# A change to a kernel

A Trainium2 kernel in Tile. Each change is traced through the code before it is run; then its result is given, and at the end why.

## The inputs

The reference program's inputs, by name, type and shape:

~~~text
x: float32 [4, 56, 56, 96]
L0_conv_norm_w: float32 [96]
L0_conv_norm_b: float32 [96]
L0_conv_in_w: float32 [384, 96]
L0_conv_out_w: float32 [96, 192]
L0_conv_ssm_dtw: float32 [4, 192, 12]
L0_conv_ssm_dtb: float32 [4, 192]
L0_conv_ssm_xw: float32 [4, 44, 192]
L0_conv_ssm_Alog: float32 [4, 192, 16]
L0_conv_ssm_D: float32 [4, 192]
L0_conv_dir_w: float32 [4]
L0_conv_norm2_w: float32 [96]
L0_conv_norm2_b: float32 [96]
L0_conv_ffn_w1: float32 [384, 96]
L0_conv_ffn_b1: float32 [384]
L0_conv_ffn_w2: float32 [96, 384]
L0_conv_ffn_b2: float32 [96]
L1_conv_dw_w: float32 [96, 1, 3, 3]
L1_conv_dw_b: float32 [96]
L1_conv_bn1_g: float32 [96]
L1_conv_bn1_b: float32 [96]
L1_conv_bn1_m: float32 [96]
L1_conv_bn1_v: float32 [96]
L1_conv_pw_w: float32 [96, 96]
L1_conv_pw_b: float32 [96]
L1_conv_bn2_g: float32 [96]
L1_conv_bn2_b: float32 [96]
L1_conv_bn2_m: float32 [96]
L1_conv_bn2_v: float32 [96]
L1_conv_ln_g: float32 [96]
L1_conv_ln_b: float32 [96]
L1_conv_in_proj_w: float32 [384, 96]
L1_conv_conv_w: float32 [192, 1, 3, 3]
L1_conv_conv_b: float32 [192]
L1_conv_x_proj_w: float32 [4, 38, 192]
L1_conv_dt_w: float32 [4, 192, 6]
L1_conv_dt_b: float32 [4, 192]
L1_conv_A_logs: float32 [768, 16]
L1_conv_Ds: float32 [768]
L1_conv_out_norm_g: float32 [192]
L1_conv_out_norm_b: float32 [192]
L1_conv_out_proj_w: float32 [96, 192]
L1_conv_fus_w: float32 [96, 192]
L1_conv_fus_b: float32 [96]
L1_conv_fus_ln_g: float32 [96]
L1_conv_fus_ln_b: float32 [96]
L2_attn_Wqkv: float32 [96, 288]
L2_attn_bqkv: float32 [288]
L2_attn_Wff: float32 [96, 96]
L2_attn_bff: float32 [96]
L2_ffn_W1: float32 [384, 96]
L2_ffn_b1: float32 [384]
L2_ffn_W2: float32 [96, 384]
L2_ffn_b2: float32 [96]
L3_attn_Wqkv: float32 [96, 288]
L3_attn_bqkv: float32 [288]
L3_attn_Wff: float32 [96, 96]
L3_attn_bff: float32 [96]
L3_ffn_W1: float32 [384, 96]
L3_ffn_b1: float32 [384]
L3_ffn_W2: float32 [96, 384]
L3_ffn_b2: float32 [96]
~~~

## The kernel

This version passes the check below. Parts that the changes do not touch are left out, as marked.

~~~python
from contextlib import ExitStack
from itertools import chain
import numpy as np
import concourse.bass as bass
import concourse.tile as tile
from concourse import mybir
from concourse._compat import with_exitstack
from concourse.masks import make_identity
F32 = mybir.dt.float32
F16 = mybir.dt.float16
BF16 = mybir.dt.bfloat16
F8 = mybir.dt.float8e5
# ... lines 13 to 16 left out
HS = 56
L = HS * HS
C = 96
DI = 192
NS = 16
NE = 2
NG = 3
NQ = 4
NT = 112
CW = 448
CR = CW // HS
NCW = L // CW
# ... lines 29 to 39 stand in the diff
    def __init__(self, rows):
        self.rows, self.parts, self.at, self.n = rows, [], {}, 0
    def add(self, name, a):
        a = np.asarray(a)
        a = a.reshape(a.shape[0], -1)
        if a.shape[0] < self.rows:
            a = np.concatenate([a, np.zeros((self.rows - a.shape[0], a.shape[1]), a.dtype)], 0)
        self.at[name] = (self.n, a.shape[1])
        self.parts.append(a)
        self.n += a.shape[1]
    def array(self):
        return np.ascontiguousarray(np.concatenate(self.parts, 1))
# ... lines 52 to 54 left out
def lay_out(i):
    i = {k: np.asarray(v) for k, v in i.items()}
    c96, c128, w96, w128, q96, q128 = Cols(C), Cols(128), Cols(C), Cols(128), Cols(C), Cols(128)
    p0, p1 = "L0_conv_", "L1_conv_"
    for n in ("norm_w", "norm_b", "norm2_w", "norm2_b", "ffn_b2"):
        c96.add("0" + n, i[p0 + n][:, None])
    for n in (
        "dw_b bn1_g bn1_b bn1_m bn1_v pw_b bn2_g bn2_b bn2_m bn2_v ln_g ln_b fus_b fus_ln_g fus_ln_b"
    ).split():
        c96.add("1" + n, i[p1 + n][:, None])
    c96.add("1dw_w", i[p1 + "dw_w"].reshape(C, 9))
    for l in "23":
        c96.add(l + "bq", i[f"L{l}_attn_bqkv"][:C, None])
        c96.add(l + "bff", i[f"L{l}_attn_bff"][:, None])
        c96.add(l + "b2", i[f"L{l}_ffn_b2"][:, None])
        c128.add(l + "b1", i[f"L{l}_ffn_b1"].reshape(3, 128).T)
    scan = (
        (i[p0 + "ssm_xw"], i[p0 + "ssm_dtw"], i[p0 + "ssm_dtb"], i[p0 + "ssm_Alog"], i[p0 + "ssm_D"]),
        (
            i[p1 + "x_proj_w"],
            i[p1 + "dt_w"],
            i[p1 + "dt_b"],
# ... lines 77 to 80 left out
    wd = np.zeros((2, 4, 128, WD), np.float32)
    for l, (xw, dw, db, al, dd) in enumerate(scan):
        r = RANK[l]
        for k in range(4):
# ... lines 85 to 89 left out
            wt = np.zeros((128, C), np.float32)
            for e in range(NE):
                wt[64 * e + 32 : 64 * e + 32 + r] = dw[k].T[:, C * e : C * e + C]
            bias = np.zeros((128, NE), np.float32)
# ... lines 94 to 104 left out
    ):
        c128.add(n + "a", v[:128])
        c128.add(n + "b", v[128:])
    w96.add("0in", _in_blocks(i[p0 + "in_w"].T))
    w96.add("1in", _in_blocks(i[p1 + "in_proj_w"].T))
    w96.add("0w1", i[p0 + "ffn_w1"].T)
# ... lines 111 to 119 left out
    for l in "23":
        w96.add(l + "qkv", i[f"L{l}_attn_Wqkv"])
        w96.add(l + "ff", i[f"L{l}_attn_Wff"])
        q96.add(l + "w1", i[f"L{l}_ffn_W1"].T)
        q128.add(l + "w2", i[f"L{l}_ffn_W2"].T.reshape(3, 128, C).transpose(1, 0, 2))
    bqkv = np.stack([i[f"L{l}_attn_bqkv"] for l in "23"])
    cols = {"c96": c96, "c128": c128, "w96": w96, "w128": w128, "q96": q96, "q128": q128}
    arrays = {"x": np.ascontiguousarray(i["x"]).reshape(NB, L, C), "bqkv": bqkv, "wd": wd}
    arrays.update({k: v.array() for k, v in cols.items()})
    return arrays, {k: v.at for k, v in cols.items()}
class Net:
    def __init__(self, ctx, tc, aps, at, out):
        self.tc, self.nc, self.aps, self.at, self.out = tc, tc.nc, aps, at, out
        pool = lambda name, **kw: ctx.enter_context(tc.tile_pool(name=name, **kw))
        self.const = pool("const", bufs=1)
        self.big = pool("big", bufs=1)
        self.psum = pool("psum", bufs=1, space=bass.MemoryType.PSUM)
        self.dram = pool("dram", bufs=1, space=bass.MemoryType.DRAM)
        self.setup()
        self.dg = None
        self.U = [self.big.tile([C, L], F32, name=f"U{e}") for e in range(NE)]
        self.Y = [self.big.tile([C, L], F32, name=f"Y{e}") for e in range(NE)]
        self.sp = pool("scan", bufs=2)
        self.wp = pool("work", bufs=2)
        d = lambda name, *shape: [self.dram.tile(list(shape), F32, name=f"{name}{i}") for i in range(NB)]
# ... lines 145 to 151 stand in the diff
        a, n = self.at[group][name]
        return self.tiles[group][:, a : a + n]
    def fold(self, name, w, g=None):
        nc = self.nc
        n = w.shape[1]
        o = self.const.tile([C, n], F32, name=name)
        if g is not None:
            nc.vector.tensor_scalar_mul(o, w, g)
            w = o
        ps = self.ps()
        nc.tensor.matmul(ps[:C, :n], self.avg96, w, start=True, stop=True)
        nc.vector.tensor_tensor(o, w, ps[:C, :n], ALU.subtract)
        return o
    def fold_bias(self, name, w, b, extra=None):
        nc = self.nc
        o = self.const.tile([128, 3], F32, name=name)
        ps = self.ps()
        for m in range(3):
            nc.tensor.matmul(ps[:, m : m + 1], w[:, 128 * m : 128 * m + 128], b, start=True, stop=True)
        if extra is None:
# ... lines 172 to 175 left out
    def small(self, name, rows, cols, *terms):
        nc = self.nc
        o = self.const.tile([rows, cols], F32, name=name)
        ps = self.ps()
        for i, (a, b) in enumerate(terms):
            nc.tensor.matmul(ps[:rows, :cols], a, b, start=i == 0, stop=i == len(terms) - 1)
        nc.vector.tensor_copy(o, ps[:rows, :cols])
        return o
    def setup(self):
        nc, tc, const = self.nc, self.tc, self.const
        par = self.par
        self.tiles = {}
        for g in ("c96", "c128", "w128"):
            t = const.tile(list(self.aps[g].shape), F32, name=g)
            nc.scalar.dma_start(t, self.aps[g])
            self.tiles[g] = t
        self.qkv = const.tile([C + 1, 2, 3 * C], F32, name="qkv")
        for n in range(2):
            nc.scalar.dma_start(self.qkv[C : C + 1, n, :], self.aps["bqkv"][n : n + 1, :])
        self.ident = const.tile([128, 128], F32, name="ident")
# ... lines 196 to 204 left out
        self.avg96 = const.tile([C, C], F32, name="avg96")
        nc.vector.memset(self.avg96, 1.0 / C)
        self.cen96 = const.tile([C, C], F32, name="cen96")
        nc.vector.tensor_tensor(self.cen96, self.ident[:C, :C], self.avg96, ALU.subtract)
        self.avg192 = const.tile([128, 1], F32, name="avg192")
# ... lines 210 to 216 left out
        self.eps = {}
        for e in (1e-5, 1e-6):
            self.eps[e] = const.tile([128, 1], F32, name=f"eps{int(1e6 * e + 0.5)}")
# ... lines 220 to 239 left out
        self.cscale = const.tile([128, 4], F32, name="cscale")
        nc.vector.memset(self.cscale, 1.0)
        nc.vector.tensor_copy(self.cscale[:NS], w[:NS])
        self.skip = []
# ... lines 244 to 256 left out
        for n, bias in (("bn1", "1dw_b"), ("bn2", "1pw_b")):
# ... lines 258 to 261 left out
            nc.vector.tensor_tensor(s, s, par("c96", f"1{n}_g"), ALU.mult)
            nc.vector.tensor_tensor(t, par("c96", bias), par("c96", f"1{n}_m"), ALU.subtract)
            nc.vector.tensor_tensor(t, t, s, ALU.mult)
            nc.vector.tensor_tensor(t, t, par("c96", f"1{n}_b"), ALU.add)
            bn[n] = (s, t)
        self.bn1 = bn["bn1"]
        self.w1q = const.tile([C, 2, 3, 128], F8, name="w1q")
        self.w2q = const.tile([128, 2, 3, C], F8, name="w2q")
        self.b1q = const.tile([128, 2, 3], F32, name="b1q")
        self.b2q = const.tile([C, 2], F32, name="b2q")
        with tc.tile_pool(name="stage", bufs=1) as st:
# ... lines 273 to 278 left out
            for n, l in enumerate("23"):
                t = st.tile([128, 3], F8, name="b1s")
                nc.vector.tensor_copy(t, par("c128", l + "b1"), saturate=False)
                nc.vector.tensor_copy(self.b1q[:, n, :], t)
                t = st.tile([C, 1], F8, name="b2s")
                nc.vector.tensor_copy(t, par("c96", l + "b2"), saturate=False)
                nc.vector.tensor_copy(self.b2q[:, n : n + 1], t)
            t = st.tile(list(self.aps["w96"].shape), F32, name="w96")
            nc.scalar.dma_start(t, self.aps["w96"])
            self.tiles["w96"] = t
            c96 = lambda n: par("c96", n)
            self.in_w = [
                self.fold("in0", par("w96", "0in"), c96("0norm_w")),
                self.fold("in1", par("w96", "1in"), c96("1ln_g")),
            ]
            self.in_b = [
                self.fold_bias("inb0", par("w96", "0in"), c96("0norm_b")),
                self.fold_bias("inb1", par("w96", "1in"), c96("1ln_b")),
            ]
            self.w1 = self.fold("w1", par("w96", "0w1"), c96("0norm2_w"))
            self.b1 = self.fold_bias("b1", par("w96", "0w1"), c96("0norm2_b"), par("c128", "0b1"))
            self.wff = const.tile([C, 2, C], F32, name="wff")
            self.wqt = const.tile([C, 2, C], F32, name="wqt")
            for n, l in enumerate("23"):
                f = st.tile([C, 3 * C], F32, name="qkvf")
                w = par("w96", l + "qkv")
                ps = self.ps()
                nc.tensor.matmul(ps[:C, : 3 * C], self.avg96, w, start=True, stop=True)
                nc.vector.tensor_tensor(self.qkv[:C, n], w, ps[:C, : 3 * C], ALU.subtract)
                ps = self.ps()
                nc.tensor.transpose(ps[:C, :C], self.qkv[:C, n, :C], self.ident[:C, :C])
                nc.vector.tensor_copy(self.wqt[:, n], ps[:C, :C])
                nc.vector.tensor_copy(self.wff[:, n], par("w96", l + "ff"))
            s2, t2 = bn["bn2"]
            t = st.tile([C, C], F32, name="pws")
            nc.vector.tensor_scalar_mul(t, par("w96", "1pw"), s2)
            self.wc = self.small("wc", C, C, (t, par("w96", "1fa")))
            self.bf = self.small("bf", C, 1, (par("w96", "1fa"), t2))
            nc.vector.tensor_tensor(self.bf, self.bf, c96("1fus_b"), ALU.add)
            out = par("w96", "1out")
            self.wyg, self.wyb = [], []
            for n, s in (("a", slice(0, 128)), ("b", slice(128, DI))):
                rows = s.stop - s.start
                y = self.small("wy" + n, rows, C, (out[:, s], par("w96", "1fb")))
                for l, p in ((self.wyg, "1g"), (self.wyb, "1b")):
                    t = const.tile([rows, C], F32, name="w" + p + n)
                    nc.vector.tensor_scalar_mul(t, y, par("c128", p + n)[:rows])
                    l.append(t)
# ... lines 327 to 406 stand in the diff
        return ps
    def scans(self):
        nc, sp = self.nc, self.sp
        chunks = []
        for l in range(2):
            for i in range(NB):
                for n, (orient, rev) in enumerate(ORDER):
                    for step in range(NCS):
                        ch = Step()
                        ch.l, ch.i, ch.orient, ch.rev, ch.step = l, i, orient, rev, step
                        ch.k = 2 * orient + rev if l == 0 else orient + 2 * rev
                        ch.c = NCS - 1 - step if rev else step
# ... lines 419 to 440 stand in the diff
            b = self.spread_b(ch, q)
            v = sp.tile([128, NG, CS], F32, name="v", bufs=3)
            ahead = NQ * e + q not in OWN
            if ahead:
                nc.gpsimd.tensor_tensor(v[:, 2], ch.du[e][:, 2], ch.cb[q][:, 1], ALU.mult)
            return b, v, ahead
        nxt = begin(0)
        das = [decay(0, g) for g in range(NG)]
# ... lines 449 to 480 stand in the diff
                if g == 2 and ch.step < NCS - 1:
# ... lines 482 to 497 stand in the diff
            self.y = self.psum.tile([128, 512], F32, tag="y", name="y", bufs=1)[:, :CS]
        for n, g in enumerate((0, 1, 2, 2)):
            nc.tensor.matmul(
                self.y[32 * n : 32 * n + 32], self.four, hc[:, g], start=q == 0 or n == 3, stop=n == 3,
# ... lines 502 to 524 stand in the diff
        blocks = [slice(q * NT, (q + 1) * NT) for q in range(4)]
# ... lines 526 to 560 stand in the diff
        return t
    def diagonals(self, *weights):
        t = self.wp.tile([128, 9, 192], F32, name="dg", bufs=1)
        out, n = [], 0
        for w in weights:
            p = w.shape[0]
# ... lines 567 to 572 stand in the diff
    def conv(self, diag, win, lo, *parts):
        taps = [4, 0, 1, 2, 3, 5, 6, 7, 8]
        for n, tap in enumerate(taps):
            dy, dx = tap // 3 - 1, tap % 3 - 1
            x0, x1 = max(0, -dx), min(HS, HS - dx)
            for ps, r0, rows in parts:
                o = ps.rearrange("p (a b) -> p a b", b=HS)
                a, e = max(r0, -dy), min(r0 + rows, HS - dy)
                self.nc.tensor.matmul(
# ... lines 582 to 589 stand in the diff
        self.nc.sync.dma_start(
# ... lines 591 to 617 stand in the diff
        w2 = par("w128", "0w2").rearrange("p (m c) -> p m c", m=3)
        def part(c):
            s = slice(c * CW, (c + 1) * CW)
# ... lines 621 to 774 stand in the diff
                    return
# ... lines 776 to 809 stand in the diff
        else:
            nc.vector.tensor_tensor(self.g, self.g, ps, ALU.add)
    def attention(self, n):
        nc = self.nc
        m = C + 1
        def step(rows, *terms):
            ps = self.ps()[:rows, :C]
            nc.tensor.matmul(ps, *terms, start=True, stop=True)
# ... lines 818 to 872 stand in the diff
    shape, dtype = inputs["x"].shape, inputs["x"].dtype
    data, at = lay_out(inputs)
    nc = _bacc.Bacc("TRN2", target_bir_lowering=False, num_devices=1)
    arrays, aps = {}, {}
    for name, a in data.items():
        arrays[f"in_{name}_dram"] = a
        aps[name] = nc.dram_tensor(
            f"in_{name}_dram", a.shape, mybir.dt.from_np(a.dtype), kind="ExternalInput"
        ).ap()
    out = nc.dram_tensor("out_0_dram", (NB, L, C), mybir.dt.from_np(dtype), kind="ExternalOutput").ap()
    with tile.TileContext(nc) as tc:
        tile_net(tc, aps, at, out)
    r = _run(nc, [arrays], core_ids=[0])
    return r.results[0]["out_0_dram"].reshape(shape)
~~~

## The check

Each version is built for the chip and then run in the instruction-level simulator with its race detector on. The run must end, and the outputs must be finite and agree with the reference within bounds. A version can fail by a data race, a semaphore race, a deadlock, NaN or inf, wrong values, a read of memory that it has not written, or a refusal by the build. The simulator fills memory that was never written with NaN and refuses most reads of bytes that still belong to an earlier tile. Tile gives a tile its slot at its first write; tiles of one tag take their slots in the order in which the code first writes them, while other ready work may be reordered; a deadlock over slots is found when the kernel is built.

## Change 1, to the kernel above

~~~diff
--- before.py
+++ after.py
@@ -29,11 +29,13 @@
 CS = 448
 NCS = L // CS
 RANK = (12, 6)
-NW = 10
-NWIN = 2
-UNITS = 4 * NCS * NE * NG * NQ
-OWN = (5, 6)
-LAST = NE * NG * NQ
+NW = 14
+NWIN = 3
+OWN = (4, 5)
+FULL = 4 * NCS * NE * NQ - 13
+TURNS = (150, 150, 150, 150, 150, 220, 220, 220)
+BANKS = 2
+DEPTH = 3
 ORDER = ((0, 0), (0, 1), (1, 0), (1, 1))
 WD = NE * 128 + C + NE + NE * NQ * NG
 class Cols:
@@ -145,7 +147,7 @@
         self.xd, self.xrd = d("x", C, L), d("xr", C, L)
         self.ud, self.zd, self.yd, self.md = d("u", DI, L), d("z", DI, L), d("y", DI, L), d("m", DI, L)
     def ps(self):
-        return self.psum.tile([128, 512], F32, tag="ps", name="ps", bufs=3)
+        return self.psum.tile([128, 512], F32, tag="ps", name="ps", bufs=BANKS)
     def w(self, rows=128):
         return self.wp.tile([128, CW], F32, tag="w", name="w", bufs=NW)[:rows]
     def par(self, group, name):
@@ -327,80 +329,118 @@
     def in_order(self, a, orient, lo, n):
         a = a.rearrange("p (h w) -> p w h" if orient else "p (h w) -> p h w", w=HS)
         return a[:, lo // HS : (lo + n) // HS, :]
+    def pp(self):
+        return self.psum.tile([128, 512], F32, tag="pp", name="pp", bufs=1)[:, :CS]
     def project_step(self, ch):
+        ch.ps = self.pp()
+        for e in range(NE):
+            self.nc.tensor.matmul(
+                ch.ps.rearrange("p (a b) -> p a b", b=HS), ch.par.wx[:, e],
+                self.in_order(self.U[e], ch.orient, ch.c * CS, CS), start=e == 0, stop=e == NE - 1,
+            )
+    def parameters(self, ch):
         nc, sp = self.nc, self.sp
-        l, i, k = ch.l, ch.i, ch.k
         if ch.first:
             for n in range(4):
                 a = slice(n * L // 4, (n + 1) * L // 4)
                 for e in range(NE):
-                    nc.sync.dma_start(self.U[e][:, a], self.ud[i][C * e : C * e + C, a])
+                    nc.sync.dma_start(self.U[e][:, a], self.ud[ch.i][C * e : C * e + C, a])
         if ch.step == 0:
+            self.p = p = Step()
             wd = sp.tile([128, WD], F32, name="wd")
-            nc.sync.dma_start(wd, self.aps["wd"][l, k])
+            nc.sync.dma_start(wd, self.aps["wd"][ch.l, ch.k])
             a = NE * 128
-            self.wx = wd[:C, :a].rearrange("p (e m) -> p e m", e=NE)
-            self.wt = wd[:, a : a + C]
+            p.wx = wd[:C, :a].rearrange("p (e m) -> p e m", e=NE)
+            p.wt = wd[:, a : a + C]
             a += C
-            self.dtb = wd[:C, a : a + NE]
-            na = sp.tile([128, NE, NQ, NG], F32, name="na")
-            nc.scalar.activation(na.rearrange("p e q g -> p (e q g)"), wd[:, a + NE :], AF.Exp)
-            nc.gpsimd.tensor_scalar_mul(na, na, -1.0)
-            self.na = na
-            self.carry = sp.tile([128, NE, NQ, NG], F32, name="carry")
-        ch.na, ch.carry, ch.wt, ch.dtb = self.na, self.carry, self.wt, self.dtb
-        ps = self.ps()[:, :CS]
-        for e in range(NE):
-            nc.tensor.matmul(
-                ps.rearrange("p (a b) -> p a b", b=HS), self.wx[:, e],
-                self.in_order(self.U[e], ch.orient, ch.c * CS, CS), start=e == 0, stop=e == NE - 1,
-            )
+            p.dtb = wd[:C, a : a + NE]
+            p.alog = wd[:, a + NE :]
+            p.na = sp.tile([128, NE, NQ, NG], F32, name="na")
+            p.carry = sp.tile([128, NE, NQ, NG], F32, name="carry")
+        ch.par = self.p
+    def rows(self, ch):
+        nc, sp, p = self.nc, self.sp, ch.par
+        if ch.step == 0:
+            na = p.na.rearrange("p e q g -> p (e q g)")
+            nc.scalar.activation(na, p.alog, AF.Exp)
+            nc.vector.tensor_scalar_mul(na, na, -1.0)
         ch.cf = sp.tile([128, CS], F32, name="cf")
-        if l == 0:
-            nc.scalar.activation(ch.cf, ps, AF.Copy, scale=self.cscale[:, k : k + 1])
+        if ch.l == 0:
+            nc.scalar.activation(ch.cf, ch.ps, AF.Copy, scale=self.cscale[:, ch.k : ch.k + 1])
         else:
-            nc.scalar.copy(ch.cf, ps)
+            nc.scalar.copy(ch.cf, ch.ps)
+    def step_sizes(self, ch):
+        nc = self.nc
         ch.cd = self.dram.tile([2 * NS, CS], F32, tag="cd", name="cd", bufs=3)
         nc.sync.dma_start(ch.cd, ch.cf[: 2 * NS])
-    def step_sizes(self, ch):
-        nc, sp = self.nc, self.sp
-        r = RANK[ch.l]
-        ch.dtc, ch.dd = [], []
-        ps = [self.ps()[:C, :CS] for e in range(NE)]
+        self.step_size(ch, 0)
+    def step_size(self, ch, e):
+        rows = slice(64 * e + 32, 64 * e + 32 + RANK[ch.l])
+        ch.ps = self.pp()[:C]
+        self.nc.tensor.matmul(ch.ps, ch.par.wt[rows], ch.cf[rows], start=True, stop=True)
+    def softplus(self, ch):
         for e in range(NE):
-            rows = slice(64 * e + 32, 64 * e + 32 + r)
-            nc.tensor.matmul(ps[e], ch.wt[rows], ch.cf[rows], start=True, stop=True)
-        for e in range(NE):
-            dt = sp.tile([C, CS], F32, name="dtc")
-            nc.scalar.activation(dt, ps[e], AF.Softplus, bias=ch.dtb[:, e : e + 1])
-            d = self.dram.tile([2, C, CS], F32, tag="dd", name="dd", bufs=4)
-            nc.sync.dma_start(d[0], dt)
+            if e:
+                self.step_size(ch, e)
+            dt = self.sp.tile([C, CS], F32, name="dtc")
+            self.nc.scalar.activation(dt, ch.ps, AF.Softplus, bias=ch.par.dtb[:, e : e + 1])
             ch.dtc.append(dt)
-            ch.dd.append(d)
     def times_u(self, ch, e):
-        nc = self.nc
         du = self.sp.tile([C, CS], F32, name="duc")
-        nc.gpsimd.tensor_tensor(
+        self.nc.gpsimd.tensor_tensor(
             du.rearrange("p (a b) -> p a b", b=HS),
             ch.dtc[e].rearrange("p (a b) -> p a b", b=HS),
             self.in_order(self.U[e], ch.orient, ch.c * CS, CS),
             ALU.mult,
         )
-        nc.sync.dma_start(ch.dd[e][1], du)
-    def spread(self, ch, e):
-        for n, l in ((0, ch.dt), (1, ch.du)):
-            t = self.sp.tile([128, NG, CS], F32, name="dt" if n == 0 else "du")
-            for s in range(4):
-                self.nc.sync.dma_start(
-                    t[32 * s : 32 * s + 32], ch.dd[e][n].rearrange("(g d) t -> d g t", d=32)
-                )
-            l.append(t)
+        ch.duc.append(du)
+    def park(self, l, t):
+        d = self.dram.tile([C, CS], F32, tag="dd", name="dd", bufs=8)
+        self.nc.sync.dma_start(d, t)
+        l.append(d)
+    def spread(self, l, d, name):
+        t = self.sp.tile([128, NG, CS], F32, name=name)
+        for s in range(4):
+            self.nc.sync.dma_start(t[32 * s : 32 * s + 32], d.rearrange("(g d) t -> d g t", d=32))
+        l.append(t)
     def fetch(self, ch, q):
         t = self.sp.tile([128, 2, CS], F32, name="cb", bufs=6)
         rows = ch.cd.rearrange("(k n) t -> n k t", k=2)
         for s in range(4):
             self.nc.sync.dma_start(t[32 * s : 32 * s + 32], rows[q + 4 * s].partition_broadcast(32))
         ch.cb.append(t)
+    def prepare(self, ch, follow, r):
+        if r == 0:
+            self.spread(ch.du, ch.dud[1], "du")
+            self.spread(ch.dt, ch.dtd[1], "dt")
+            self.fetch(ch, 3)
+        if follow is None:
+            return
+        if r == 0:
+            self.rows(follow)
+        elif r == 1:
+            self.step_sizes(follow)
+        elif r == 2:
+            self.softplus(follow)
+        elif r == 3:
+            self.times_u(follow, 0)
+            for e in range(NE):
+                self.park(follow.dtd, follow.dtc[e])
+        elif r == 4:
+            self.times_u(follow, 1)
+            self.park(follow.dud, follow.duc[0])
+            self.spread(follow.dt, follow.dtd[0], "dt")
+        elif r == 5:
+            self.park(follow.dud, follow.duc[1])
+            self.spread(follow.du, follow.dud[0], "du")
+        if r > 4:
+            self.fetch(follow, r - 5)
+    def prepare_ahead(self, far, r):
+        if far is not None:
+            if r == 5:
+                self.parameters(far)
+            elif r == 7:
+                self.project_step(far)
     def spread_b(self, ch, q):
         ps = self.psum.tile([128, 512], F32, tag="b", name="b", bufs=1)[:, :CS]
         self.nc.tensor.matmul(ps, self.sel[:, q], ch.cf, start=True, stop=True)
@@ -419,22 +459,23 @@
                         ch.first = n == 0 and step == 0
                         ch.skip = n == 0
                         ch.last = n == 3 and step == NCS - 1
-                        ch.dt, ch.du, ch.cb = [], [], []
+                        for n_ in ("dt", "du", "cb", "dtc", "duc", "dtd", "dud"):
+                            setattr(ch, n_, [])
                         chunks.append(ch)
-        ch = chunks[0]
-        self.project_step(ch)
-        self.step_sizes(ch)
-        self.times_u(ch, 0)
-        self.spread(ch, 0)
-        self.times_u(ch, 1)
-        for q in range(3):
-            self.fetch(ch, q)
+        first, second = chunks[:2]
+        self.parameters(first)
+        self.project_step(first)
+        for r in range(8):
+            self.prepare(Step(), first, r) if r else self.rows(first)
+        self.parameters(second)
+        self.project_step(second)
         rounds = [(ch, e, q) for ch in chunks for e in range(NE) for q in range(NQ)]
         nexts = dict(zip(chunks, chunks[1:]))
+        afters = dict(zip(chunks, chunks[2:]))
         def decay(n, g):
             ch, e, q = rounds[n]
             da = self.psum.tile([128, 512], F32, tag="da", name="da", bufs=3)[:, :CS]
-            nc.scalar.activation(da, ch.dt[e][:, g], AF.Exp, scale=ch.na[:, e, q, g : g + 1])
+            nc.scalar.activation(da, ch.dt[e][:, g], AF.Exp, scale=ch.par.na[:, e, q, g : g + 1])
             return da
         def begin(n):
             ch, e, q = rounds[n]
@@ -449,32 +490,24 @@
         late = None
         for n, (ch, e, q) in enumerate(rounds):
             r = NQ * e + q
-            follow = nexts.get(ch)
-            if r == 0:
-                self.spread(ch, 1)
-                self.fetch(ch, 3)
-            if follow is not None:
-                if r == 3:
-                    self.project_step(follow)
-                elif r == 4:
-                    self.step_sizes(follow)
-                    self.times_u(follow, 0)
-                elif r == 5:
-                    self.spread(follow, 0)
-                    self.times_u(follow, 1)
-                if r > 4:
-                    self.fetch(follow, r - 5)
             way = slice(None, None, -1) if ch.rev else slice(None)
             end = 0 if ch.rev else CS - 1
             b, v, ahead = nxt
-            at = ch.carry[:, e, q]
+            at = ch.par.carry[:, e, q]
             for g in range(2 if ahead else 3):
                 nc.vector.tensor_tensor(v[:, g], ch.du[e][:, g], b, ALU.mult)
             more = n + 1 < len(rounds)
             if more:
                 nxt = begin(n + 1)
+            self.prepare(ch, nexts.get(ch), r)
+            yield "C", n, r
+            self.prepare_ahead(afters.get(ch), r)
+            if late is not None and late[2] == 0 and n > 1:
+                self.keep_sums(*rounds[n - 2])
             for g in range(NG):
                 da, das[g] = das[g], None
+                if g == 2:
+                    yield "F", n, r
                 nc.vector.tensor_tensor_scan(
                     v[:, g, way], da[:, way], v[:, g, way], at[:, g : g + 1] if ch.step else 0.0, ALU.mult, ALU.add
                 )
@@ -482,16 +515,14 @@
                     nc.scalar.copy(at.unsqueeze(2), v[:, :, end : end + 1])
                 if more:
                     das[g] = decay(n + 1, g)
-                if g < 2:
-                    yield ch
             hc = sp.tile([128, NG, CS], F32, name="hc")
             nc.gpsimd.tensor_tensor(hc, v, ch.cb[q][:, 0].unsqueeze(1).to_broadcast([128, NG, CS]), ALU.mult)
             if late is not None:
                 self.add_up(*late)
             late = (ch, e, q, hc)
-            yield ch
         self.add_up(*late)
-        yield None
+        self.keep_sums(ch, e, q)
+        yield "C", len(rounds), 0
     def add_up(self, ch, e, q, hc):
         nc = self.nc
         if q == 0:
@@ -502,23 +533,22 @@
             )
         if q < NQ - 1:
             return
+        o = self.y[:C].rearrange("p (a b) -> p a b", b=HS)
+        a, w = (self.U[e], self.skip[ch.l][:, e]) if ch.skip else (self.Y[e], self.ident[:C, :C])
+        nc.tensor.matmul(o, w, self.in_order(a, ch.orient, ch.c * CS, CS), start=False, stop=True)
+    def keep_sums(self, ch, e, q):
         y = self.in_order(self.Y[e], ch.orient, ch.c * CS, CS)
-        o = self.y[:C].rearrange("p (a b) -> p a b", b=HS)
-        if ch.skip:
-            u = self.in_order(self.U[e], ch.orient, ch.c * CS, CS)
-            nc.tensor.matmul(o, self.skip[ch.l][:, e], u, start=False, stop=True)
-        else:
-            nc.tensor.matmul(o, self.ident[:C, :C], y, start=False, stop=True)
-        nc.scalar.copy(y, o)
+        self.nc.scalar.copy(y, self.y[:C].rearrange("p (a b) -> p a b", b=HS))
         if ch.last:
-            nc.sync.dma_start(self.yd[ch.i][C * e : C * e + C], self.Y[e])
+            self.nc.sync.dma_start(self.yd[ch.i][C * e : C * e + C], self.Y[e])
     def factor(self, x):
-        nc = self.nc
-        xc = self.ps()
-        nc.tensor.matmul(xc[:C, :CW], self.cen96, x, start=True, stop=True)
-        sq = self.w(C)
-        nc.scalar.activation(sq, xc[:C, :CW], AF.Square)
-        return sq, xc[:C, :CW]
+        xc = self.ps()[:C, :CW]
+        self.nc.tensor.matmul(xc, self.cen96, x, start=True, stop=True)
+        return xc
+    def squares(self, xc):
+        sq = self.w(xc.shape[0])
+        self.nc.scalar.activation(sq, xc, AF.Square)
+        return sq
     def spread_factor(self, eps, *terms):
         nc = self.nc
         ps = self.ps()
@@ -526,35 +556,51 @@
         for q, b in enumerate(blocks):
             for n, (sq, avg) in enumerate(terms):
                 nc.tensor.matmul(ps[:NT, q : q + 1], sq[:, b], avg, start=n == 0, stop=n == len(terms) - 1)
-        rs = self.wp.tile([NT, 4], F32, name="rs", bufs=2)
+        yield "F0"
+        rs = self.wp.tile([NT, 4], F32, name="rs", bufs=6)
         nc.scalar.activation(rs, ps[:NT, :4], AF.Identity, bias=self.eps[eps][:NT])
         nc.gpsimd.tensor_tensor(rs, rs, self.power[:NT], ALU.pow)
+        yield "C1"
         ps = self.ps()[:C, :CW]
         for q, b in enumerate(blocks):
             nc.tensor.matmul(
                 ps[:, b], rs[:, q : q + 1].to_broadcast([NT, C]), self.ident[:NT, :NT], start=True, stop=True
             )
         return ps
+    def normed(self, eps, x, held, out=None):
+        xc = self.factor(x)
+        yield "F0"
+        sq = self.squares(xc)
+        yield "C1"
+        f = yield from self.spread_factor(eps, (sq, self.avg96[:, :1]))
+        yield f"C{held}"
+        out = self.w(C) if out is None else out
+        self.nc.vector.tensor_tensor(out, x, f, ALU.mult)
+        return out
     def project(self, l, i, xr, s):
         nc = self.nc
         b = self.in_b[l]
         d = (self.ud, self.md)[l][i]
-        tiles = []
-        for m in range(3):
-            ps = self.ps()[:, :CW]
-            nc.tensor.matmul(ps, self.in_w[l][:, 128 * m : 128 * m + 128], xr, start=True, stop=True)
-            t = self.w()
-            if m == 0:
-                nc.scalar.activation(t, ps, AF.Identity, bias=b[:, 0:1])
-                nc.sync.dma_start(d[:128, s], t)
-            elif m == 1:
-                nc.scalar.activation(t, ps, AF.Silu, bias=b[:, 1:2])
-                nc.sync.dma_start(self.zd[i][:128, s], t)
-            else:
-                nc.scalar.activation(t[64:], ps[64:], AF.Silu, bias=b[64:, 2:3])
-                nc.sync.dma_start(self.zd[i][128:, s], t[64:])
-                nc.scalar.activation(t[:64], ps[:64], AF.Identity, bias=b[:64, 2:3])
-                nc.sync.dma_start(d[128:, s], t[:64])
+        yield "C2"
+        ps = []
+        for m in (1, 2):
+            ps.append(self.ps()[:, :CW])
+            nc.tensor.matmul(ps[-1], self.in_w[l][:, 128 * m : 128 * m + 128], xr, start=True, stop=True)
+        yield "C1"
+        t = [self.w(), self.w()]
+        nc.scalar.activation(t[0], ps[0], AF.Silu, bias=b[:, 1:2])
+        nc.scalar.activation(t[1][64:], ps[1][64:], AF.Silu, bias=b[64:, 2:3])
+        nc.scalar.activation(t[1][:64], ps[1][:64], AF.Identity, bias=b[:64, 2:3])
+        p = self.ps()[:, :CW]
+        nc.tensor.matmul(p, self.in_w[l][:, :128], xr, start=True, stop=True)
+        yield "F0"
+        nc.sync.dma_start(self.zd[i][:128, s], t[0])
+        nc.sync.dma_start(self.zd[i][128:, s], t[1][64:])
+        nc.sync.dma_start(d[128:, s], t[1][:64])
+        t = self.w()
+        nc.scalar.activation(t, p, AF.Identity, bias=b[:, 0:1])
+        yield "C0"
+        nc.sync.dma_start(d[:128, s], t)
     def get(self, d, rows, s):
         t = self.w(rows)
         self.nc.sync.dma_start(t, d[:, s])
@@ -567,6 +613,7 @@
             d = t[:p, :, n : n + p]
             for tap in range(9):
                 self.nc.gpsimd.tensor_scalar_mul(d[:, tap], self.ident[:p, :p], w[:, tap : tap + 1])
+                yield "F0"
             out.append(d)
             n += p
         return out
@@ -582,8 +629,8 @@
                     o[:, a - r0 : e - r0, x0:x1], diag[:, tap], win[:, a + dy - lo : e + dy - lo, x0 + dx : x1 + dx],
                     start=n == 0, stop=n == 8,
                 )
-            if n % 3 == 2:
-                yield
+            if n % 2 and n < 8:
+                yield "C1"
     def window(self, d, rows, c):
         lo, hi = max(0, CR * c - 1), min(HS, CR * c + CR + 1)
         t = self.wp.tile([128, CR + 2, HS], F32, name="win", bufs=NWIN)[:rows]
@@ -591,27 +638,38 @@
             t[:, : hi - lo].rearrange("p a b -> p (a b)"), d[:, lo * HS : hi * HS]
         )
         return t, lo
+    def overlap(self, part, n, depth):
+        live, c = [], 0
+        while live or c < n:
+            if self.slot == "C" and c < n and len(live) < depth:
+                live.append([part(c), "C0", 0])
+                c += 1
+            for g in list(live):
+                new = int(g[1][1:])
+                if g[1][0] == self.slot and sum(h[2] for h in live) - g[2] + new <= BANKS:
+                    g[1], g[2] = next(g[0], None), new
+                    if g[1] is None:
+                        live.remove(g)
+            yield
     def load(self, i):
         nc = self.nc
         def part(c):
             s = slice(c * CW, (c + 1) * CW)
             t = self.w(NT)[:, : 4 * C].rearrange("q (t c) -> q t c", t=4)
             nc.sync.dma_start(t, self.aps["x"][i, s].rearrange("(t q) c -> q t c", q=NT))
+            yield "C0"
+            yield "C1"
             ps = self.ps()[:C, :CW]
             for q in range(4):
                 nc.tensor.transpose(ps[:, q * NT : (q + 1) * NT], t[:, q, :], self.ident[:NT, :NT])
+            yield "F0"
             x = self.w(C)
             nc.scalar.copy(x, ps)
+            yield "C1"
             nc.sync.dma_start(self.xd[i][:, s], x)
-            yield
-            sq, _ = self.factor(x)
-            yield
-            f = self.spread_factor(1e-6, (sq, self.avg96[:, :1]))
-            xr = self.w(C)
-            nc.vector.tensor_tensor(xr, x, f, ALU.mult)
-            yield
-            self.project(0, i, xr, s)
-        yield from overlap(part, NCW)
+            xr = yield from self.normed(1e-6, x, 0)
+            yield from self.project(0, i, xr, s)
+        yield from self.overlap(part, NCW, DEPTH)
     def middle(self, i):
         nc = self.nc
         par = self.par
@@ -621,154 +679,191 @@
             d, z = self.yd[i], self.zd[i]
             ya, yb, za, zb = self.get(d[:128], 128, s), self.get(d[128:], 64, s), self.get(z[:128], 128, s), self.get(z[128:], 64, s)
             x = self.get(self.xd[i], C, s)
+            yield "C0"
+            yield "C1"
             nc.vector.tensor_tensor(ya, ya, za, ALU.mult)
             nc.vector.tensor_tensor(yb, yb, zb, ALU.mult)
-            yield
             ps = self.ps()[:C, :CW]
             nc.tensor.matmul(ps, par("w128", "0outa"), ya, start=True, stop=False)
             nc.tensor.matmul(ps, par("w128", "0outb")[:64], yb, start=False, stop=True)
+            yield "C1"
             nc.vector.tensor_tensor(x, x, ps, ALU.add)
-            yield
-            sq, _ = self.factor(x)
-            yield
-            f = self.spread_factor(1e-6, (sq, self.avg96[:, :1]))
-            xr = self.w(C)
-            nc.vector.tensor_tensor(xr, x, f, ALU.mult)
-            yield
-            g = []
-            for m in range(3):
-                ps = self.ps()[:, :CW]
-                nc.tensor.matmul(ps, self.w1[:, m * 128 : (m + 1) * 128], xr, start=True, stop=True)
+            xr = yield from self.normed(1e-6, x, 1)
+            g, ps = [], [self.ps()[:, :CW]]
+            nc.tensor.matmul(ps[0], self.w1[:, :128], xr, start=True, stop=True)
+            yield "C0"
+            g.append(self.w())
+            nc.scalar.activation(g[0], ps[0], AF.Gelu, bias=self.b1[:, :1])
+            yield "C2"
+            for m in (1, 2):
+                ps.append(self.ps()[:, :CW])
+                nc.tensor.matmul(ps[m], self.w1[:, m * 128 : (m + 1) * 128], xr, start=True, stop=True)
+            yield "C0"
+            for m in (1, 2):
                 g.append(self.w())
-                nc.scalar.activation(g[m], ps, AF.Gelu, bias=self.b1[:, m : m + 1])
-            yield
+                nc.scalar.activation(g[m], ps[m], AF.Gelu, bias=self.b1[:, m : m + 1])
+            yield "C1"
             ps = self.ps()[:C, :CW]
             for m in range(3):
                 nc.tensor.matmul(ps, w2[:, m, :], g[m], start=m == 0, stop=m == 2)
+            yield "C1"
             nc.vector.scalar_tensor_tensor(x, ps, par("c96", "0ffn_b2"), x, ALU.add, ALU.add)
             nc.sync.dma_start(self.xd[i][:, s], x)
-            yield
-            sq, _ = self.factor(x)
-            yield
-            f = self.spread_factor(1e-5, (sq, self.avg96[:, :1]))
-            xr = self.w(C)
-            nc.vector.tensor_tensor(xr, x, f, ALU.mult)
-            yield
-            self.project(1, i, xr, s)
-        yield from overlap(part, NCW)
+            xr = yield from self.normed(1e-5, x, 0)
+            yield from self.project(1, i, xr, s)
+        yield from self.overlap(part, NCW, DEPTH)
         if self.dg is None:
-            self.dg = self.diagonals(par("c128", "1conv_wa"), par("c128", "1conv_wb")[:64])
+            yield from self.run(self.diagonals(par("c128", "1conv_wa"), par("c128", "1conv_wb")[:64]))
+            self.dg = self.got
         dga, dgb = self.dg
         def convolve(c):
             s = slice(c * CW, (c + 1) * CW)
             wa, lo = self.window(self.md[i][:128], 128, c)
             wb, _ = self.window(self.md[i][128:], 64, c)
+            yield "C0"
+            yield "C1"
             ps = self.ps()[:, :CW]
             yield from self.conv(dga, wa, lo, (ps, c * CR, CR))
+            yield "C1"
             t = self.w()
             nc.scalar.activation(t, ps, AF.Silu, bias=par("c128", "1conv_ba"))
-            nc.sync.dma_start(self.ud[i][:128, s], t)
             ps = self.ps()
-            t = self.w(64)
             o = [ps[64 * h : 64 * h + 64, : CW // 2] for h in range(2)]
             yield from self.conv(dgb, wb, lo, *[(o[h], c * CR + h * CR // 2, CR // 2) for h in range(2)])
+            nc.sync.dma_start(self.ud[i][:128, s], t)
+            yield "C0"
+            t = self.w(64)
             for h in range(2):
                 nc.scalar.activation(
                     t[:, h * CW // 2 : (h + 1) * CW // 2], o[h], AF.Silu, bias=par("c128", "1conv_bb")[:64]
                 )
+            yield "C0"
             nc.sync.dma_start(self.ud[i][128:, s], t)
-        yield from overlap(convolve, NCW, 1)
+        yield from self.overlap(convolve, NCW, 2)
+    def run(self, part):
+        def whole(_):
+            yield "C1"
+            self.got = yield from part
+        yield from self.overlap(whole, 1, 1)
     def tail(self, i):
         nc = self.nc
         par = self.par
         if len(self.dg) > 1:
-            self.dg = self.diagonals(par("c96", "1dw_w"))
+            yield from self.run(self.diagonals(par("c96", "1dw_w")))
+            self.dg = self.got
         (dgx,) = self.dg
         def part(c):
             s = slice(c * CW, (c + 1) * CW)
             d, z = self.yd[i], self.zd[i]
             ya, yb, za, zb = self.get(d[:128], 128, s), self.get(d[128:], 64, s), self.get(z[:128], 128, s), self.get(z[128:], 64, s)
-            pa, pb = self.ps()[:, :CW], self.ps()[:64, :CW]
+            win, lo = self.window(self.xd[i], C, c)
+            yield "C0"
+            yield "C1"
+            pa = self.ps()[:, :CW]
             nc.tensor.matmul(pa, self.cen192, ya, start=True, stop=False)
             nc.tensor.matmul(pa, self.neg192[:64], yb, start=False, stop=True)
+            yield "F1"
+            sa = self.squares(pa)
+            yield "C1"
+            aa = self.w()
+            nc.vector.tensor_tensor(aa, za, pa, ALU.mult)
+            pb = self.ps()[:64, :CW]
             nc.tensor.matmul(pb, self.neg192[:, :64], ya, start=True, stop=False)
             nc.tensor.matmul(pb, self.cen192[:64, :64], yb, start=False, stop=True)
-            nc.scalar.activation(ya, pa, AF.Square)
-            nc.scalar.activation(yb, pb, AF.Square)
-            aa, ab = self.w(), self.w(64)
-            nc.vector.tensor_tensor(aa, za, pa, ALU.mult)
+            yield "F1"
+            sb = self.squares(pb)
+            yield "C1"
+            ab = self.w(64)
             nc.vector.tensor_tensor(ab, zb, pb, ALU.mult)
-            yield
-            f = self.spread_factor(1e-5, (ya, self.avg192), (yb, self.avg192[:64]))
+            f = yield from self.spread_factor(1e-5, (sa, self.avg192), (sb, self.avg192[:64]))
+            yield "F0"
             rs = self.w(C)
             nc.scalar.copy(rs, f)
+            yield "C1"
             ps = self.ps()[:C, :CW]
             nc.tensor.matmul(ps, self.wyg[0], aa, start=True, stop=False)
             nc.tensor.matmul(ps, self.wyg[1], ab, start=False, stop=True)
+            yield "C1"
             fo = self.w(C)
             nc.vector.tensor_tensor(fo, rs, ps, ALU.mult)
-            yield
-            win, lo = self.window(self.xd[i], C, c)
             ps = self.ps()[:C, :CW]
             yield from self.conv(dgx, win, lo, (ps, c * CR, CR))
+            yield "F0"
             co = self.w(C)
             nc.scalar.activation(co, ps, AF.Relu, bias=self.bn1[1], scale=self.bn1[0])
+            yield "C1"
             ps = self.ps()[:C, :CW]
             nc.tensor.matmul(ps, self.wc, co, start=True, stop=False)
             nc.tensor.matmul(ps, self.wyb[0], za, start=False, stop=False)
             nc.tensor.matmul(ps, self.wyb[1], zb, start=False, stop=True)
+            yield "C1"
             nc.vector.scalar_tensor_tensor(fo, ps, self.bf, fo, ALU.add, ALU.add)
-            yield
-            sq, xc = self.factor(fo)
+            xc = self.factor(fo)
+            yield "F0"
+            sq = self.squares(xc)
             nc.scalar.activation(fo, xc, AF.Copy, scale=par("c96", "1fus_ln_g"))
-            yield
-            f = self.spread_factor(1e-5, (sq, self.avg96[:, :1]))
+            yield "C1"
+            f = yield from self.spread_factor(1e-5, (sq, self.avg96[:, :1]))
+            yield "C1"
             nc.vector.tensor_tensor(fo, fo, f, ALU.mult)
             x = self.w(C)
             r = c * CR - lo
             nc.vector.scalar_tensor_tensor(
                 x, fo, par("c96", "1fus_ln_b"), win[:, r : r + CR].rearrange("p a b -> p (a b)"), ALU.add, ALU.add
             )
-            yield
             nc.sync.dma_start(self.md[i][:C, s], x)
             yield from self.gram(0, i, c, x, s)
-        yield from overlap(part, NCW)
+        yield from self.overlap(part, NCW, DEPTH)
         for n in range(2):
-            wq, bq = self.attention(n)
-            yield
+            yield from self.run(self.attention(n))
+            wq, bq = self.got
             def ffn(c):
                 s = slice(c * CW, (c + 1) * CW)
                 d = self.md[i][:C]
                 x, xr = self.get(d, C, s), self.get(self.xrd[i], C, s)
+                yield "C0"
+                yield "C1"
                 ps = self.ps()[:C, :CW]
                 nc.tensor.matmul(ps, wq, xr, start=True, stop=True)
+                yield "C1"
                 nc.vector.scalar_tensor_tensor(x, ps, bq, x, ALU.add, ALU.add)
-                yield
-                sq, xc = self.factor(x)
+                xc = self.factor(x)
+                yield "F0"
+                sq = self.squares(xc)
                 xs = self.w(C)
                 nc.scalar.copy(xs, xc)
-                yield
-                f = self.spread_factor(1e-5, (sq, self.avg96[:, :1]))
-                xq = self.wp.tile([C, CW], F8, name="xq", bufs=1)
+                yield "C1"
+                f = yield from self.spread_factor(1e-5, (sq, self.avg96[:, :1]))
+                yield "C1"
+                xq = self.wp.tile([C, CW], F8, name="xq", bufs=DEPTH)
                 nc.vector.tensor_tensor(xq, xs, f, ALU.mult, saturate=False)
-                yield
-                hq = self.wp.tile([128, 3, CW], F8, name="hq", bufs=1)
+                h = self.wp.tile([128, 3, CW], F16, name="h", bufs=1)
+                ps = self.ps()[:, :CW]
+                nc.tensor.matmul(ps, self.w1q[:, n, 0, :], xq, start=True, stop=True)
+                yield "F0"
+                nc.scalar.copy(h[:, 0], ps)
+                yield "C2"
+                ps = []
+                for m in (1, 2):
+                    ps.append(self.ps()[:, :CW])
+                    nc.tensor.matmul(ps[-1], self.w1q[:, n, m, :], xq, start=True, stop=True)
+                yield "F0"
+                for m in (1, 2):
+                    nc.scalar.copy(h[:, m], ps[m - 1])
+                yield "C1"
+                hq = self.wp.tile([128, 3, CW], F8, name="hq", bufs=2)
                 for m in range(3):
-                    ps = self.ps()[:, :CW]
-                    nc.tensor.matmul(ps, self.w1q[:, n, m, :], xq, start=True, stop=True)
-                    h = self.wp.tile([128, CW], F16, name="h", bufs=1)
-                    nc.scalar.copy(h, ps)
-                    nc.vector.tensor_scalar(h, h, self.b1q[:, n, m : m + 1], 0.0, ALU.add, ALU.max)
-                    nc.vector.tensor_copy(hq[:, m], h, saturate=False)
-                yield
+                    nc.vector.tensor_scalar(h[:, m], h[:, m], self.b1q[:, n, m : m + 1], 0.0, ALU.add, ALU.max)
+                nc.vector.tensor_copy(hq, h, saturate=False)
                 ps = self.ps()[:C, :CW]
                 for m in range(3):
                     nc.tensor.matmul(ps, self.w2q[:, n, m, :], hq[:, m], start=m == 0, stop=m == 2)
-                y = self.wp.tile([128, CW], F16, name="h", bufs=1)[:C]
+                yield "F0"
+                y = self.wp.tile([C, CW], F16, name="yq", bufs=DEPTH)
                 nc.scalar.copy(y, ps)
+                yield "C1"
                 nc.vector.tensor_scalar(y, y, self.b2q[:, n : n + 1], None, ALU.add)
                 nc.vector.tensor_tensor(x, x, y, ALU.add)
-                yield
                 if n == 0:
                     nc.sync.dma_start(d[:, s], x)
                     yield from self.gram(1, i, c, x, s)
@@ -776,34 +871,34 @@
                 ps = self.ps()
                 for q in range(4):
                     nc.tensor.transpose(ps[:NT, q * C : (q + 1) * C], x[:, q * NT : (q + 1) * NT], self.ident[:C, :C])
+                yield "F0"
                 o = self.w()
                 nc.scalar.copy(o[:NT, : 4 * C], ps[:NT, : 4 * C])
+                yield "C0"
                 nc.sync.dma_start(
                     self.out[i, s].rearrange("(t q) c -> q t c", q=NT),
                     o[:NT, : 4 * C].rearrange("q (t c) -> q t c", t=4),
                 )
-            yield from overlap(ffn, NCW)
+            yield from self.overlap(ffn, NCW, DEPTH)
     def gram(self, n, i, c, x, s):
         nc = self.nc
-        sq, _ = self.factor(x)
-        yield
-        f = self.spread_factor(1e-5, (sq, self.avg96[:, :1]))
-        xr = self.wp.tile([C + 1, CW], F32, name="xra", bufs=1)
-        nc.gpsimd.memset(xr[C : C + 1], 1.0)
-        nc.vector.tensor_tensor(xr[:C], x, f, ALU.mult)
+        xr = self.wp.tile([C + 1, CW], F32, name="xra", bufs=DEPTH)
+        nc.vector.memset(xr[C : C + 1], 1.0)
+        yield from self.normed(1e-5, x, 1, xr[:C])
         nc.sync.dma_start(self.xrd[i][:, s], xr[:C])
-        yield
         m = C + 1
         ps = self.ps()
         for q in range(4):
             nc.tensor.transpose(ps[:NT, q * m : (q + 1) * m], xr[:, q * NT : (q + 1) * NT], self.ident[:m, :m])
+        yield "F0"
         t = self.w()
         nc.scalar.copy(t[:NT, : 4 * m], ps[:NT, : 4 * m])
-        yield
+        yield "C1"
         ps = self.ps()[:m, :m]
         for q in range(4):
             a = t[:NT, q * m : (q + 1) * m]
             nc.tensor.matmul(ps, a, a, start=q == 0, stop=q == 3)
+        yield "C0"
         if c == 0:
             self.g = self.wp.tile([m, m], F32, name="gram", bufs=2)
             nc.vector.tensor_copy(self.g, ps)
@@ -818,55 +913,64 @@
             o = self.wp.tile([m, C], F32, tag="at", name="at", bufs=2)[:rows]
             return ps, o
         ps, gv = step(m, self.g, self.qkv[:, n, 2 * C :])
+        yield "C1"
         nc.vector.tensor_copy(gv, ps)
         ps, kv = step(C, gv, self.qkv[:, n, C : 2 * C])
+        yield "C1"
         nc.vector.tensor_tensor(kv, ps, self.mask.rearrange("p a b -> p (a b)"), ALU.mult)
         ps, p = step(C, kv, self.wff[:, n])
+        yield "C1"
         nc.vector.tensor_copy(p, ps)
         l = "23"[n]
         ps = self.ps()[:C, :1]
         nc.tensor.matmul(ps, p, self.par("c96", l + "bq"), start=True, stop=True)
+        yield "C1"
         bq = self.wp.tile([C, 1], F32, name="bq", bufs=2)
         nc.vector.tensor_tensor(bq, ps, self.par("c96", l + "bff"), ALU.add)
         ps, _ = step(C, self.wqt[:, n], p)
+        yield "C0"
         wq = self.wp.tile([C, C], F32, name="wq", bufs=2)
         nc.vector.tensor_copy(wq, ps)
         return wq, bq
 class Step:
     pass
-def overlap(part, n, depth=2):
-    live, done, c = [], object(), 0
-    while live or c < n:
-        if c < n and len(live) < depth:
-            live.append(part(c))
-            c += 1
-        for g in list(live):
-            if next(g, done) is done:
-                live.remove(g)
-            yield
 @with_exitstack
 def tile_net(ctx: ExitStack, tc: tile.TileContext, aps, at, out):
     net = Net(ctx, tc, aps, at, out)
-    for _ in net.load(0):
-        pass
+    def alone(stage):
+        net.slot = "C"
+        for _ in stage:
+            net.slot = "CF"[net.slot == "C"]
+    alone(net.load(0))
     beside = [
         [net.load(1), net.load(2), net.load(3)], [net.middle(0)], [net.middle(1)], [net.middle(2)], [net.middle(3)],
         [net.tail(0)], [net.tail(1)], [net.tail(2)],
     ]
-    lengths = [120] + 4 * [125] + 3 * [275]
-    rest = iter(())
-    for n, ch in enumerate(net.scans()):
-        p, u = divmod(n, UNITS)
-        if u == 1 and p < len(beside):
-            rest, taken = chain(*beside[p]), 0
-        if u >= 1:
-            due = lengths[min(p, 7)] * u // (UNITS - LAST)
-            if u >= UNITS - LAST:
-                due = 10**6
-            while taken < due and next(rest, rest) is not rest:
+    rounds = 4 * NCS * NE * NQ
+    E = mybir.EngineType
+    with tc.manual_schedule(engines={E.PE, E.Activation, E.DVE, E.Pool}):
+        rest = iter(())
+        for slot, n, r in net.scans():
+            p, u = divmod(n, rounds)
+            net.slot = slot
+            if slot == "C" and u == 1 and p < 8:
+                rest, taken = chain(*beside[p]), 0
+            if u < 1 or p == 8:
+                continue
+            if slot == "F":
+                next(rest, None)
+            elif (r != 2 or p > 4) and taken * FULL <= TURNS[p] * u:
                 taken += 1
-    for _ in net.tail(3):
-        pass
+                next(rest, None)
+            if u == FULL and slot == "F":
+                left = 0
+                while True:
+                    net.slot = "CF"[net.slot == "C"]
+                    if next(rest, rest) is rest:
+                        break
+                    left += 1
+                print("phase", p, "turns", taken, "left", left)
+    alone(net.tail(3))
 def kernel(**inputs):
     import concourse.bacc as _bacc
     from concourse.bass_utils import run_bass_kernel_spmd as _run
~~~

### Trace

1. The diff in order.
- Constants: NW 10→14, NWIN 2→3, `BANKS = 2`, `DEPTH = 3`, new OWN, FULL and TURNS.
- `ps()` drops to two PSUM slots. A new tag `pp` takes one.
- Scan preparation is split into `parameters`, `rows`, `step_sizes`, `softplus`, `park`, `spread`, `prepare` and `prepare_ahead`. Tags: `wd`, `na`, `carry`, `cf`, `dtc`, `duc`, `dt`, `du`, `cb`, and DRAM `cd` with `bufs=3` and `dd` with `bufs=8`.
- `add_up` loses its evacuation to `keep_sums`.
- `spread_factor`, `normed`, `project` and `conv` now yield labels.
- `overlap` becomes a method that admits sections by slot letter and bank count.
- `load`, `middle`, `tail`, `gram` and `attention` are cut into labelled sections. `xq`, `h`, `hq`, `yq` and `xra` change shape or count.
- The driver uses `tc.manual_schedule` for PE, Activation, DVE and Pool.

2. PSUM space: ps 2, pp 1, b 1, y 1, da 3. That is 8 banks of 2 KiB, which is all the Trainium skill gives per partition, so it fits exactly. The SBUF total cannot be formed, because many `const` tiles are in lines left out.

3. Is `pp` (one slot) overwritten too early? `project_step(far)` writes it at r == 7. The next round 0 reads it in `rows` by a ScalarE copy. `step_size(0)` writes it at r == 1. `softplus` at r == 2 reads it, writes e=1 and reads again. Nothing is held from r == 2 to r == 7. At the start, `first` finishes `softplus` before `second` projects. One slot suffices.

4. Is `y` read before the next unit writes it? The fourth-quarter `add_up` for unit round m is called in round m+1. `keep_sums(*rounds[n - 2])` runs in round m+2, when `late[2] == 0`, ahead of that round's `add_up`, which allocates the next `y`. For m=3 it is called at n=5, where `late` is round 4 with q=0. The order is right. The last unit has its own call.

5. How does `overlap` account for banks? A label's digit is the count held after its section, and the test is `sum(h[2] for h in live) - g[2] + new <= BANKS`. In `project`, "C2" makes two banks. The next section reads both with Silu/Identity before it allocates `p`, so it ends with one, then "F0". In `middle`, each "C1" section reads its old bank before it writes a new one. The ps count holds. It counts only banks, however, not `w` or `h` slots.

6. Does tag `w` with 14 slots hold in `middle`? A part loads five tiles. With A, B, D started one C slot apart: A has 5, then B makes 10. In the third C slot A multiplies and runs its matmuls, which are the last uses of ya, yb, za and zb, before D's loads. The tally is 1+5+5 = 11. These loads fit.

7. The same question for `tail.part`, where za and zb live on to `wyb`. Its sections:
 - T0 [C0] loads ya, yb, za, zb
 - T1 [C0] empty
 - T2 [C1] `pa`
 - T3 [F1] sa
 - T4 [C1] aa, then the `pb` matmuls (last use of ya, yb)
 - T5 [F1] sb
 - T6 [C1] `ab = self.w(64)`, then the `spread_factor` matmuls (last use of sa, sb)

 By hand, oldest part first, C and F alternating:
 - C1: A T0, w in use 4.
 - C2: A T1, B T0, 8.
 - C3: A T2, B T1, D T0, 12. F3: A T3 takes sa, 13.
 - C4: A T4 takes aa, 14, then releases ya and yb, 12. B T2 runs, banks 1+1. D T1. F4: A T5 takes sb, 13; B T3 takes sa, 14.
 - C5: A T6 is admitted, since B holds one bank and new is 1. It writes `ab`, the fifteenth tile.

8. Is any of the fourteen free at C5? A holds za, zb, sa, aa, sb. B holds ya, yb, za, zb, sa. D holds four loads. That is 5+5+4 = 14. A's sa and sb end with A's spread matmuls, which follow `ab` in the code. They also need a ps bank, while both are taken: A's `pb`, whose DVE reader is the `ab` multiply itself, and B's `pa`. B's ya and yb end at B's T4, whose PE matmuls come after A's spread matmuls. D's tiles end later still.

9. Could reordering free a slot? The call is made inside `with tc.manual_schedule(engines={E.PE, E.Activation, E.DVE, E.Pool})`, whose name and argument fix those queues to code order. DVE stands at `ab`, PE at A's spread matmul, and every release lies behind one of them. `ab` waits for a `w` slot, and each `w` slot waits for something after `ab`. The cycle closes. Skipped C calls only add F slots; they leave the relative order of sections unchanged.

10. Does `h` with `bufs=1` hold in `ffn`? Sections: S0, S1 [C0]; S2, S3 [C1]; S4 [F0]; S5 [C1]; S6 [F0]; S7, S8 [C1]; S9 [F0] writes `h[:, 0]`; S10 [C2]; S11 [F0] writes `h[:, 1]` and `h[:, 2]`; S12 [C1] last reads h.
 - C4: A S3, B S2, D S1. F4: A S4.
 - C5: A S5, B S3; D is refused at 2+1. F5: A S6, B S4.
 - C6: A S7, B S5. F6: B S6.
 - C7: A S8, B S7. F7: A S9 takes the only `h`.
 - C8: A S10 needs 2 beside B's 1, refused. B S8 runs, D S2 runs. F8: B S9 writes a second `h`.

 A's h is released only after A's S11, which is behind B's copy on the ScalarE queue. This is a second cycle of the same kind, reached later.

11. Remaining places, briefly. `xra`, `xq` and `yq` have DEPTH slots for three parts, and `win` has three slots for three parts. `h` is F16 in SBUF and `hq` F8, both written by ordinary copies as before. The `memset` of the ones row moves to DVE and starts at partition 96, inside the tile. `wt` and `cf` rows keep matching start partitions. Nothing here fails.

12. Weighing: the two slot cycles follow from deterministic section order. The `w` cycle in the first `tail(0)` is met before the `h` cycle. A deadlock over slots is found when the kernel is built, so no value or race is reached. The main uncertainties are the SBUF total, which may be near the limit, and the exact behaviour of the manual schedule. The forecast is a deadlock on the fifteenth `w` tile.

Verdict before the run: it deadlocks (chance of passing: 6 in 100).

### Result

The version deadlocked.

~~~text
DeadlockException: Deadlock detected!
Tile win_41477 (needed by I-41478, InstDMACopy from kernel.py::637) is waiting for a slot of tag 'win' (without tag= or offset=, a tile's tag is its name) of pool 'work' (bufs=3); all of that tag's slots are held by win_40524, win_40565, win_40614.
Tile wd_44220 (needed by I-44221, InstDMACopy from kernel.py::351) is waiting for a slot of tag 'wd' (without tag= or offset=, a tile's tag is its name) of pool 'scan' (bufs=2); all of that tag's slots are held by wd_39826, wd_41979.
Tile w_40686 (needed by I-40687, InstTensorTensor from kernel.py::777) is waiting for a slot of tag 'w' (without tag= or offset=, a tile's tag is its name) of pool 'work' (bufs=14); all of that tag's slots are held by w_40520, w_40522, w_40557, w_40559, w_40561, w_40563, w_40606, w_40608, w_40610, w_40612, w_40623, w_40647, w_40661, w_40663.
Tile da_40706 (needed by I-40707, InstActivation from kernel.py::478) is waiting for a slot of tag 'da' (without tag= or offset=, a tile's tag is its name) of pool 'psum' (bufs=3); all of that tag's slots are held by da_40656, da_40659, da_40667.
Tile ps_40688 (needed by I-40689, InstMatmult from kernel.py::558) is waiting for a slot of tag 'ps' (without tag= or offset=, a tile's tag is its name) of pool 'psum' (bufs=2); all of that tag's slots are held by ps_40649, ps_40652.
If the tiles on a line above must be live at the same time, raise bufs= for their tag or give some of them another tag.
  line 987, in kernel: with tile.TileContext(nc) as tc:
~~~

## Trying a fix

Steps 7 to 9 found it: `w_40686`, the `ab` multiply, is the fifteenth tile against bufs=14, and `ps_40688` is the spread bank behind it. Step 10's `h` cycle is mended too. So is `keep_sums`, which at u == 1 follows the yield whose section already loads `yd`.

~~~diff
--- before.py
+++ after.py
@@ -30,5 +30,5 @@
 NCS = L // CS
 RANK = (12, 6)
-NW = 14
+NW = 13
 NWIN = 3
 OWN = (4, 5)
@@ -501,8 +501,8 @@
                 nxt = begin(n + 1)
             self.prepare(ch, nexts.get(ch), r)
+            if late is not None and late[2] == 0 and n > 1:
+                self.keep_sums(*rounds[n - 2])
             yield "C", n, r
             self.prepare_ahead(afters.get(ch), r)
-            if late is not None and late[2] == 0 and n > 1:
-                self.keep_sums(*rounds[n - 2])
             for g in range(NG):
                 da, das[g] = das[g], None
@@ -756,8 +756,9 @@
             s = slice(c * CW, (c + 1) * CW)
             d, z = self.yd[i], self.zd[i]
-            ya, yb, za, zb = self.get(d[:128], 128, s), self.get(d[128:], 64, s), self.get(z[:128], 128, s), self.get(z[128:], 64, s)
+            ya, yb = self.get(d[:128], 128, s), self.get(d[128:], 64, s)
             win, lo = self.window(self.xd[i], C, c)
             yield "C0"
             yield "C1"
+            za, zb = self.get(z[:128], 128, s), self.get(z[128:], 64, s)
             pa = self.ps()[:, :CW]
             nc.tensor.matmul(pa, self.cen192, ya, start=True, stop=False)
@@ -838,5 +839,5 @@
                 xq = self.wp.tile([C, CW], F8, name="xq", bufs=DEPTH)
                 nc.vector.tensor_tensor(xq, xs, f, ALU.mult, saturate=False)
-                h = self.wp.tile([128, 3, CW], F16, name="h", bufs=1)
+                h = self.wp.tile([128, 3, CW], F16, name="h", bufs=DEPTH)
                 ps = self.ps()[:, :CW]
                 nc.tensor.matmul(ps, self.w1q[:, n, 0, :], xq, start=True, stop=True)
@@ -852,5 +853,5 @@
                     nc.scalar.copy(h[:, m], ps[m - 1])
                 yield "C1"
-                hq = self.wp.tile([128, 3, CW], F8, name="hq", bufs=2)
+                hq = self.wp.tile([128, 3, CW], F8, name="hq", bufs=1)
                 for m in range(3):
                     nc.vector.tensor_scalar(h[:, m], h[:, m], self.b1q[:, n, m : m + 1], 0.0, ALU.add, ALU.max)
@@ -860,5 +861,5 @@
                     nc.tensor.matmul(ps, self.w2q[:, n, m, :], hq[:, m], start=m == 0, stop=m == 2)
                 yield "F0"
-                y = self.wp.tile([C, CW], F16, name="yq", bufs=DEPTH)
+                y = h[:C, 0]
                 nc.scalar.copy(y, ps)
                 yield "C1"
~~~

Loading `za` and `zb` in the `pa` section leaves the waiting part two tiles, so the peak at `ab` is 6+5+2 = 13, exactly NW; the loads of the first three parts of `middle` make 11, as in step 6. Each part gets its own `h`, which also holds `y`. `hq` lives in one section, so one slot serves. Per partition this adds 5376 bytes and frees 2688+1344+1792, a net saving of 448. The risks are the exact fit of `w` and a value fault still hidden. Chance of passing: 77 in 100.

The patched version passed the check.

The run confirms that the six hunks together build and agree with the reference; the patched version was not run on a chip. It cures the slot cycle. It gives up the early loads of `za` and `zb`, which now start in the `pa` section, one slot of `w` and one of `hq`. No run tested the `h` and `keep_sums` hunks alone, so neither fault is proven by a run, and the peak of 13 remains a hand count.

## Why change 1 failed

Deciding rule: a slot returns only after its tile's last reader, and tiles of one tag are first written in code order. `ab` is the last reader of A's `pb`, so that bank waits for a `w` slot. A's spread matmul waits for a `ps` bank, and B's `pa` bank is held for `aa`, a later `w` tile. Each of the fourteen `w` tiles still has a reader that must first write this `ps` tile or a later one. The cycle therefore closes by the order within the two tags, whether or not `manual_schedule` fixes the queues. `overlap` admits sections by `BANKS` and never counts `w`.

Before the change, `overlap` ran two parts of `tail` at a time, and `tail` squared into `ya` and `yb` in place.

On a chip. The build stops while the instructions are being ordered, so no program exists and nothing reaches a chip.

The trace in hindsight. The forecast was right, and by the right cause. Steps 7 and 8 decided it, and their recount holds. Step 9 took the fixed queue order from the name and argument of `manual_schedule`; the cycle does not need it, since the order of first writes within `w` and within `ps` already closes it. Step 10's cycle on `h` recounts correctly but was not run, since the build stopped first; the patched version does not have it, as it gives `h` `bufs=DEPTH`. Step 4 followed the bank `y` but not the readers of `yd`, which the last sums of a phase reach only after the next stage has begun to load. Step 6 covered only the loads of `middle`; the message names no tile there. Step 11 counted `win` as one window for each of three parts, which holds in `tail` only: the two parts of `convolve` take two windows each, four against three slots. That is a wait and not a cycle, because the first part's matmuls on its first window need nothing from the second part's second window. The SBUF doubt of step 2 is settled for the patched version, which passed; the failing one's tags counted in the forecast take 448 bytes more per partition.

To carry over. When parts are interleaved and the admission rule counts only some of the shared tags, count the live slots of every shared tag at each section. Where a new tile finds none free, check whether some slot of its tag can be freed without waiting, directly or through another tag, for that tile's own first write.
